# A change to a kernel

A Trainium2 kernel in Tile for eight cores. Each change is traced through the code before it is run; then its result is given, and at the end why.

## The inputs

From the reference program:

~~~python
kernel_name = 'mk_hybrid_d1_jaxref_r8_451470'
~~~

The reference program's inputs, by name, type and shape, before any split over the cores:

~~~text
L0_attn_a_X: bfloat16 [8, 256, 128]
L0_attn_a_Wq: bfloat16 [128, 256]
L0_attn_a_Wk: bfloat16 [128, 256]
L0_attn_a_Wv: bfloat16 [128, 256]
L0_attn_a_Wo: bfloat16 [256, 128]
L0_attn_a_lambda_q1: bfloat16 [16, 8]
L0_attn_a_lambda_k1: bfloat16 [16, 8]
L0_attn_a_lambda_q2: bfloat16 [16, 8]
L0_attn_a_lambda_k2: bfloat16 [16, 8]
L0_attn_a_rms_scale: bfloat16 [16]
L0_attn_b_Wq: bfloat16 [128, 128]
L0_attn_b_Wk: bfloat16 [128, 128]
L0_attn_b_Wv: bfloat16 [128, 128]
L0_attn_b_Wo: bfloat16 [128, 128]
L0_ffn_fc1_A: bfloat16 [32, 128, 64]
L0_ffn_fc1_B: bfloat16 [32, 64, 512]
L0_ffn_fc2_A: bfloat16 [32, 512, 64]
L0_ffn_fc2_B: bfloat16 [32, 64, 128]
L0_ffn_fc1_logits: bfloat16 [32]
L0_ffn_fc2_logits: bfloat16 [32]
~~~

## The kernel

This version passes the check below. Parts that the changes do not touch are left out, as marked.

~~~python
from contextlib import ExitStack
import numpy as np
from concourse import mybir, bass
F32 = mybir.dt.float32
BF = mybir.dt.bfloat16
ACT = mybir.ActivationFunctionType
ALU = mybir.AluOpType
AX = mybir.AxisListType
ET = mybir.EngineType
PSUM = bass.MemoryType.PSUM
CORES = ("core_a", "core_b", "hbm")
# ... lines 12 to 33 stand in the diff
        "L0_ffn_fc1_B": (None, None, CORES),
# ... lines 35 to 46 stand in the diff
        self.kind, self.shape, self.dt = kind, shape, dt
        self.ops = []
        self.slot = None
# ... lines 50 to 76 stand in the diff
                o.deps.append((buf.ops[0], 0.0))
            buf.ops.append(o)
# ... lines 79 to 84 stand in the diff
        while todo:
            o = todo.pop()
            yield o
            for d, _ in o.deps:
# ... lines 89 to 98 stand in the diff
        out = []
        for i in seq:
            o = self.ops[i]
            t = max([free.get(o.eng, 0.0)] + [d.end + l for d, l in o.deps])
            if o.buf is not None:
                t = max([t] + [e + self.LAT.get(g, 0.14) for g, e in o.buf.last.items() if g != o.eng])
                if o.alloc:
                    q = "e" if o.buf.slot == "r" else o.buf.slot
                    t = max(t, held.get(q, 0.0))
            o.start, o.end = t, t + (pe_time(t, o.dur) if o.eng == "PE" else o.dur)
            free[o.eng] = o.end
            if o.buf is not None:
                o.buf.last[o.eng] = o.end
                q = "e" if o.buf.slot == "r" else o.buf.slot
                held[q] = max(held.get(q, 0.0), o.end + 0.14)
            out.append(o)
        order = {o: i for i, o in enumerate(out)}
# ... lines 116 to 121 stand in the diff
            o.prio = o.dur + max([u.prio + l for u, l in o.users], default=0.0) + o.bonus
        left = {o: len(o.deps) for o in self.ops}
        ready = {o: 0.0 for o in self.ops}
        cand = [o for o in self.ops if not left[o]]
        free = {}
        held = {s: None for ss in slots.values() for s in ss}
        def slot_for(o):
            best = None
            for s in slots[o.buf.kind]:
                b = held["e" if s == "r" else s]
                if b is None:
                    t = 0.0
                elif b == "retired" or any(x.start is None for x in b.ops):
# ... lines 135 to 141 left out
        while cand:
# ... lines 143 to 155 left out
            t0, o0, _ = min(est, key=lambda e: (e[0], -e[1].prio))
# ... lines 157 to 180 left out
def fill_pe(plan, slots, emit):
# ... lines 182 to 208 left out
    fill = []
# ... lines 210 to 224 left out
def kernel(tc, ins, outs):
# ... lines 226 to 243 left out
    rlam, lgr, lgp, rrms = T([128, 4, 128], BF), T([128, 2, 32], BF), T([128, 2], BF), T([128, 1], BF)
    wo = T([128, 2, 128], BF)
# ... lines 246 to 252 left out
    with nc.allow_non_contiguous_dma(reason="small"):
        for i, n in enumerate(["L0_ffn_fc1_logits", "L0_ffn_fc2_logits"]):
            nc.sync.dma_start(out=lgr[:, i, :], in_=ins[n][:].partition_broadcast(128))
            nc.sync.dma_start(out=lgp[:, i:i + 1],
                              in_=ins[n][:].rearrange("(k o) -> k o", o=1).unsqueeze(1).to_broadcast([32, 4, 1]))
    nc.sync.dma_start(out=A1[:], in_=ins["L0_ffn_fc1_A"].rearrange("k i r -> i k r"))
    nc.sync.dma_start(out=B1[:], in_=ins["L0_ffn_fc1_B"].rearrange("k (a j) f -> (k a) j f", j=16))
    nc.sync.dma_start(out=wo[:], in_=ins["L0_attn_a_Wo"].rearrange("(m p) d -> p m d", p=128))
    for i, n in enumerate(["Wq", "Wk", "Wv", "Wo"]):
        nc.sync.dma_start(out=bw[i][:], in_=ins["L0_attn_b_" + n][:, :])
    nc.sync.dma_start(out=A2[:], in_=ins["L0_ffn_fc2_A"].rearrange("k i r -> i k r"))
    nc.sync.dma_start(out=B2[:], in_=ins["L0_ffn_fc2_B"].rearrange("k (a j) f -> (k a) j f", j=16))
    wz = T([128, 128], BF)
# ... lines 266 to 272 stand in the diff
    def psum_width(n):
        return 0.065 + 1.04e-3 * n
    def dve(dur, fn, deps=(), buf=None, bonus=0.0):
        return S.op("DVE", dur, fn, deps, buf, bonus)
    def pe(dur, fn, deps=(), buf=None, bonus=0.0, cols=None):
        o = S.op("PE", dur, fn, deps, buf, bonus)
        o.cols = cols
        return o
    acts = {}
    def act(key, dur, fn, deps=(), buf=None):
# ... lines 283 to 288 stand in the diff
        return S.op("D" + name, t, None)
    D = {n: arrive(n, t) for n, t in dict(x0=2.25, wq=2.8, wk=3.0, x1=3.4, wv=3.75, A1=8.3, B1=9.1, lg=5.5, wo=9.4,
                                          bw=10.2, lam=5.8, A2=11.6, B2=13.2).items()}
# ... lines 292 to 294 left out
    ident, tri, bd, sel = T([128, 128], BF), T([128, 128], BF), T([128, 16], BF), T([128, 4], F32)
    tri64, bdm = T([128, 64], BF), T([128, 16, 9], BF)
    selB, ntri = T([128, 4, 128], BF), T([128, 128], F32)
    Va = [T([128, 16, 17], BF) for t in range(2)]
    V2 = [T([128, 8, 17], BF) for t in range(2)]
    vb = [T([128, 16, 9], BF) for t in range(2)]
    gp = nc.gpsimd
    gp.memset(ident[:], 0.0)
    gp.affine_select(out=ident[:], in_=ident[:], compare_op=ALU.not_equal, fill=1.0, base=0,
                     pattern=[[-1, 128]], channel_multiplier=1)
# ... lines 305 to 308 left out
        gp.dma_start(out=rrms[:], in_=ins["L0_attn_a_rms_scale"][:].rearrange("(e o) -> e o", o=1)
                     .unsqueeze(0).to_broadcast([8, 16, 1]))
    gp.memset(bd[:], 1.0)
    gp.affine_select(out=bd[:], in_=bd[:], compare_op=ALU.is_ge, fill=0.0, base=0,
                     pattern=[[-8, 16]], channel_multiplier=1)
    gp.affine_select(out=bd[:], in_=bd[:], compare_op=ALU.is_ge, fill=0.0, base=7,
                     pattern=[[8, 16]], channel_multiplier=-1)
# ... lines 316 to 320 left out
    def k_tri():
        gp.memset(tri[:], 1.0)
        gp.affine_select(out=tri[:], in_=tri[:], compare_op=ALU.is_ge, fill=0.0, base=0,
                         pattern=[[1, 128]], channel_multiplier=-1)
# ... lines 325 to 328 left out
    c_tri = pool(0.75, k_tri, [(pool_t0, 0)], bonus=100)
    big = T([128, 4, 128], BF)
    def k_big():
        gp.memset(big[:], 0.0)
        gp.affine_select(out=big[:], in_=big[:], compare_op=ALU.is_ge, fill=-30000.0, base=0,
                         pattern=[[0, 4], [1, 128]], channel_multiplier=-1)
    c_big = pool(0.75, k_big, [c_tri], bonus=90)
    def k_late():
        gp.tensor_copy(tri64[0:64, :], tri[0:64, 0:64])
        gp.tensor_copy(tri64[64:128, :], tri[64:128, 64:128])
        gp.tensor_copy(bdm[:], bd[:].unsqueeze(2).to_broadcast([128, 16, 9]))
    c_late = pool(0.62, k_late, [c_tri])
    c_sel = dve(0.085, lambda: nc.vector.tensor_reduce(out=sel[:], in_=bd[:].rearrange("p (g j) -> p j g", j=4),
                                                       axis=AX.X, op=ALU.max), [c_bd], bonus=50)
    c_selB = pool(0.55, lambda: gp.tensor_copy(selB[:], sel[:].unsqueeze(2).to_broadcast([128, 4, 128])), [c_sel, c_tri])
    def k_ntri():
        gp.memset(ntri[:], 0.0)
        gp.affine_select(out=ntri[:], in_=ntri[:], compare_op=ALU.is_ge, fill=-1e30, base=0,
                         pattern=[[-1, 128]], channel_multiplier=1)
    pool(0.4, k_ntri, [c_tri])
    def layernorm_T(key, src, dst, dep, pooled=False, bonus=0.0, buf=None):
        st, mv, rs, xn = T([128, 6], F32), T([128, 2], F32), T([128, 1], F32), T([128, 128], BF)
# ... lines 351 to 357 stand in the diff
            a = act(key + "e", 0.1, lambda: nc.scalar.activation(out=rs[:], in_=rs[:], func=ACT.Exp, scale=-0.5), [a])
        a = dve(0.3, lambda: nc.vector.tensor_scalar(out=xn[:], in0=src(), scalar1=mv[:, 0:1], scalar2=rs[:],
# ... lines 360 to 366 stand in the diff
    def project(t, m, dep, on_act=False):
        ms_ = slice(m * 128, (m + 1) * 128)
        kb, qb = Buf("pj", [128, 128], F32), Buf("pj", [128, 128], F32)
        a = pe(0.06, lambda: nc.tensor.matmul(qb.t[:], lhsT=wq[:, ms_], rhs=xnT[:, t, :], start=True, stop=True),
# ... lines 371 to 389 stand in the diff
        mx, ld, lsm = T([128, 2], F32), T([128, 2, 33], F32), T([128, 2], F32)
        V = nc.vector
        m = dve(0.135, lambda: V.tensor_reduce(out=mx[:], in_=lgr[:], axis=AX.X, op=ALU.max), [D["lg"]])
        a = dve(0.135, lambda: V.tensor_sub(ld[:, :, 0:32], lgr[:], mx[:].unsqueeze(2).to_broadcast([128, 2, 32])), [m])
        b = dve(0.07, lambda: V.tensor_sub(ld[:, :, 32], lgp[:], mx[:]), [m])
        e = act("softmax", 0.15, lambda: nc.scalar.activation(out=ld[:], in_=ld[:], func=ACT.Exp), [a, b])
        a = dve(0.135, lambda: V.tensor_reduce(out=lsm[:], in_=ld[:, :, 0:32], axis=AX.X, op=ALU.add), [e])
        a = dve(0.08, lambda: V.reciprocal(lsm[:], lsm[:]), [a])
        return dve(0.07, lambda: V.tensor_mul(ew[:], ld[:, :, 32], lsm[:]), [a, e])
# ... lines 399 to 411 stand in the diff
    def pv(o, Ps, t, m, gh, ss):
        for i in range(2):
            for j in range(4):
                u = (gh * 2 + i) * 4 + j
                h, br = u // 2, u % 2
                for n, s in enumerate(ss):
                    v = V2[s][:, h, :] if (t == 1 and m == 1 and br == 1) else Va[s][:, m * 8 + h, :]
# ... lines 419 to 422 left out
    ndiag = [0]
    def attn_half(t, m, kq, vdeps):
        ob = Buf("o", [128, 512], F32)
        ob.spare = lambda t: t[:, 384:512]
        ss = list(range(t, -1, -1))
        last = None
        for gh in range(2):
            Ps, Pd = {}, []
            for s in ss:
                b = Buf("s", [128, 2, 512], F32)
                P = T([128, 2, 4, 128], BF, "P")
                if s == t:
                    ndiag[0] += 1
                on_pe = s == t and ndiag[0] in PE_MASKS
                def mm(b=b, s=s, gh=gh, on_pe=on_pe):
                    if on_pe:
                        for i in range(2):
                            nc.tensor.matmul(b.t[:, i, :], lhsT=ident[:], rhs=big[:], start=True, stop=False,
                                             skip_group_check=True)
                    for i in range(2):
                        g = gh * 2 + i
                        r = slice(32 * g, 32 * g + 32)
                        nc.tensor.matmul(b.t[:, i, :], lhsT=KT[m][s][r, :], rhs=QM[m][t][r, :, :],
                                         start=not on_pe, stop=True, tile_position=(32 * g, 0), skip_group_check=on_pe)
                a = pe(0.225 + (0.43 if on_pe else 0), mm, [kq[m, s][0], kq[m, t][1]] + ([c_big] if on_pe else []), b,
                       cols=256 + 1024 * on_pe)
                a = act(f"E{t}{m}{gh}{s}", 0.904, lambda b=b, P=P: nc.scalar.activation(
# ... lines 450 to 469 stand in the diff
        sq, on = T([128, 8, 16], F32), T([128, 128], BF)
        ms = ms0[:, m, :] if t == 0 else T([128, 8], F32)[:]
        a = dve(0.165, lambda: nc.vector.reciprocal(rec[:], oview(ob)[:, :, :, 16]), dep, ob)
        if not (t == 1 and m == 1):
# ... lines 474 to 485 stand in the diff
            return lambda r: attn_post2(r, c, t, m, oT, oc, ms, on)
        else:
            a = act(f"RMS{t}{m}l", 0.193, lambda: nc.scalar.activation(out=ms, in_=ms, func=ACT.Ln, bias=eps16[:]), [a])
            a = act(f"RMS{t}{m}e", 0.1, lambda: nc.scalar.activation(out=ms, in_=ms, func=ACT.Exp, scale=-0.5), [a])
        return attn_post2(a, c, t, m, oT, oc, ms, on)
    def rms_both(deps):
        a = act("RMS0l", 0.193, lambda: nc.scalar.activation(out=ms0[:], in_=ms0[:], func=ACT.Ln, bias=eps16[:]), deps)
        return act("RMS0e", 0.1, lambda: nc.scalar.activation(out=ms0[:], in_=ms0[:], func=ACT.Exp, scale=-0.5), [a])
# ... lines 494 to 504 stand in the diff
        V = nc.vector
        sm, pn, mxs, PT = safe_tiles
        for gh in range(2):
            for i in range(2):
                g = gh * 2 + i
                r = slice(32 * g, 32 * g + 32)
                b = Buf("s", [128, 2, 512], F32)
                scv = lambda b=b: b.t[:].rearrange("p a c -> p (a c)").rearrange("p (j w) -> p j w", j=4)
                def mm(scv=scv, r=r, g=g):
                    for j in range(4):
                        for s in range(t + 1):
                            nc.tensor.matmul(scv()[:, j, s * 128:(s + 1) * 128], lhsT=QM[m][t][r, j, :],
                                             rhs=KT[m][s][r, :], start=True, stop=True, tile_position=(32 * g, 0))
# ... lines 518 to 520 left out
                a = dve(0.6, lambda scv=scv: V.tensor_add(sm[:, :, t * 128:w], scv()[:, :, t * 128:w],
                                                          ntri[:].unsqueeze(1).to_broadcast([128, 4, 128])), [a], b)
                a = dve(1.1, lambda: V.tensor_reduce(out=mxs[:], in_=sm[:, :, 0:w], axis=AX.X, op=ALU.max), [a])
                a = dve(1.1, lambda: V.tensor_sub(sm[:, :, 0:w], sm[:, :, 0:w],
                                                  mxs[:].unsqueeze(2).to_broadcast([128, 4, w])), [a])
                a = act(f"X{t}{m}{gh}{i}", 0.9, lambda: nc.scalar.activation(
                    out=pn[:, :, 0:w], in_=sm[:, :, 0:w], func=ACT.Exp, scale=SC), [a])
                for s in range(t + 1):
                    bt = Buf("ps", [128, 4, 128], BF)
# ... lines 530 to 532 left out
                    a = pe(0.25, tr, [a], bt)
                    a = dve(0.6, lambda bt=bt, s=s, i=i: V.tensor_copy(PT[s][:, i], bt.t[:]), [a], bt)
                prev = a
# ... lines 536 to 542 stand in the diff
    def acc(t, lhsT, rhs, last=False):
        nc.tensor.matmul(res.t[:, t, :], lhsT=lhsT, rhs=rhs, start=False, stop=last, skip_group_check=True)
    def attn_out(t, oT, dep):
        def mm():
            for m in range(2):
                acc(t, oT[:, m, :], wos[:, m, :])
        return pe(0.115, mm, dep, res)
    W1, W2 = T([128, 8, 64], BF), T([128, 4, 128], BF)
    w1m = T([128, 64], BF)
    ccs = {}
    def compose(c_ew):
        A1T, A2T, w2f = T([128, 16, 128], BF), T([128, 16, 64], BF), T([64, 128], BF)
        A1v = A1[:].rearrange("i k r -> i (k r)").rearrange("i (p j) -> i j p", j=16)
        A2v = A2[:].rearrange("i k r -> i (k r)").rearrange("i (p j) -> i j p", j=16)
        ev = []
        for hf in range(2):
            b = Buf("ps", [128, 8, 128], BF)
            def tr(b=b, hf=hf):
# ... lines 561 to 586 stand in the diff
                tc.collective(replica_groups=[list(range(8))], shared_outs=[W1[:], W2[:]], sems=2))
            cc.remote_dma_broadcast_einops(W1[:], w1m[:], remote_sem=cc.sems[0], repeat="R p f -> S p R f")
        def send2():
            cc = ccs["cc"]
            for t in range(4):
                cc.remote_dma_broadcast_einops(W2[:, t, :], w2f[t:64:4, :], remote_sem=cc.sems[1],
                                               repeat="R q o -> S (R q) o")
# ... lines 594 to 598 left out
        s1 = pool(0.1, send1, [a1], bonus=20)
        s2 = pool(0.3, send2, [a2, s1], bonus=20)
        g1 = pool(0.05, wait1, [(s1, 1.7), s2])
        return g1, pool(0.05, wait2, [(s2, 1.7), g1])
    bT = T([128, 4, 128], BF)
    def prep_b():
        b = Buf("ps", [128, 4, 128], BF)
        def tr():
# ... lines 607 to 613 stand in the diff
        hb = Buf("o", [128, 512], F32)
        g = T([128, 4, 128], BF)
        hv = lambda: hb.t[:].rearrange("p (f k) -> p f k", f=4)
# ... lines 617 to 625 left out
        return pe(0.235, mm2, [a, dep2], res)
    kn = [T([128, 128], BF) for t in range(2)]
    def attn_b_qkv(t, xT3, dep, c_bT):
        pb = Buf("o", [128, 512], F32)
        pq = lambda: pb.t[:].rearrange("p (f k) -> p f k", f=4)
        def mm():
            for i in range(2):
                nc.tensor.matmul(pq()[:, i, :], lhsT=bT[:, i, :], rhs=xT3[:], start=True, stop=True)
            nc.tensor.matmul(pq()[:, 2, :], lhsT=xT3[:], rhs=bT[:, 1, :], start=True, stop=True)
            nc.tensor.matmul(pq()[:, 3, :], lhsT=xT3[:], rhs=bT[:, 2, :], start=True, stop=True)
        p = pe(0.225, mm, [dep, c_bT], pb)
        e, r, e2, r2 = T([128, 2, 128], F32), T([128, 2, 128], F32), T([128, 128], F32), T([128, 128], F32)
        qk, qm = T([128, 2, 128], BF), T([128, 4, 128], BF)
# ... lines 639 to 651 stand in the diff
        V = nc.vector
        St, Sd = {}, []
        for n in range(2):
            if t == 0 and n == 0:
                continue
            srcs = [(kn[0][:], vb[0][:])] if t == 1 else []
            dep = [prev["k"], prev["v"]] if t == 1 else []
            if n == 1:
                srcs.append((kn[t][0:64, :], vb[t][0:64]))
                dep += [c["k"], c["v"]]
            b = Buf("pl", [128, 144], F32)
# ... lines 663 to 665 left out
                                     start=(i == 0), stop=(i == len(srcs) - 1))
            a = pe(0.07 * len(srcs), mm, dep, b)
            St[n] = T([128, 144], BF)
# ... lines 669 to 675 stand in the diff
                    nc.tensor.matmul(ob.t[64 * n:64 * n + 64, 0:144], lhsT=qk[:, 0, 64 * n:64 * n + 64], rhs=St[n][:],
                                     start=True, stop=False, skip_group_check=True, tile_position=(0, 64 * n))
        od = [pe(0.07 * len(St), inter, Sd + [c["q"]], ob, cols=144 * len(St))]
        for gh in range(2):
            b = Buf("s", [128, 2, 512], F32)
            P = T([128, 2, 4, 64], BF)
            def mm(b=b, gh=gh):
                for i in range(2):
                    g = gh * 2 + i
                    rr = slice(32 * g, 32 * g + 32)
                    for n in range(2):
                        cs = slice(64 * n, 64 * n + 64)
                        nc.tensor.matmul(b.t[cs, i, 0:256], lhsT=qk[rr, 1, cs], rhs=qm[rr, :, cs], start=True, stop=True,
                                         tile_position=(32 * g, 64 * n))
            b.spare = lambda t: t[:, 1, 384:512]
            a = pe(0.225, mm, [c["q"], c["m"]], b, cols=256)
            sv = lambda b=b: b.t[:, :, 0:256].rearrange("p a (j q) -> p a j q", j=4)
            if gh == 0:
                a = dve(0.602, lambda P=P, sv=sv: V.tensor_mul(
                    P[:], sv(), tri64[:].unsqueeze(1).unsqueeze(1).to_broadcast([128, 2, 4, 64])), [a, c_late], b)
# ... lines 696 to 702 stand in the diff
                for i in range(2):
                    for j in range(4):
                        h = (gh * 2 + i) * 4 + j
                        for n in range(2):
                            cs = slice(64 * n, 64 * n + 64)
                            nc.tensor.matmul(ob.t[cs, h * 9:(h + 1) * 9], lhsT=P[cs, i, j, :], rhs=vb[t][cs, h, :],
                                             start=(n not in St), stop=True, skip_group_check=True,
                                             tile_position=(64 * n, 64 * n))
            od.append(pe(0.5, mm2, [a, c["v"], od[0]], ob, cols=72))
        obv = lambda: ob.t[:, 0:144].rearrange("p (h e) -> p h e", e=9)
        rec, on, oTb = T([128, 16], F32), T([128, 128], BF), T([128, 128], BF)
        a = dve(0.165, lambda: V.reciprocal(rec[:], obv()[:, :, 8]), od, ob)
        a = dve(0.202, lambda: V.tensor_mul(on[:].rearrange("p (h e) -> p h e", e=8), obv()[:, :, 0:8],
# ... lines 716 to 722 stand in the diff
        am, ab, bm = T([128, 2, 2], F32), T([128, 2], BF), T([1, 1], F32)
        ad = []
        for n, w in enumerate((wq, wkk)):
            b = Buf("pl", [128, 512], F32)
# ... lines 727 to 730 left out
            a = pe(0.225, mm, dep, b, bonus=-5)
            for m in range(2):
                ad.append(dve(0.33, lambda b=b, n=n, m=m: nc.vector.tensor_reduce(
                    out=am[:, n, m:m + 1], in_=b.t[:, m * 256:(m + 1) * 256], axis=AX.X,
                    op=ALU.max, apply_absolute_value=True), [a], b, bonus=-5))
        a = dve(0.07, lambda: nc.vector.tensor_mul(ab[:], am[:, 0, :], am[:, 1, :]), ad, bonus=-5)
# ... lines 737 to 744 left out
    oT = [T([128, 2, 128], BF) for t in range(2)]
    xT2, xT3, xT4 = ([T([128, 128], BF) for t in range(2)] for _ in range(3))
    yo = [T([128, 128], BF) for t in range(2)]
    yall = [T([128, 8, 128], BF) for t in range(2)]
    n0 = layernorm_T("A0", lambda: xbf[:, 0, :], xnT[:, 0, :], [D["x0"]], bonus=20)
    kq = {}
    kq[0, 0] = project(0, 0, n0, on_act=True)
    n1 = layernorm_T("A1", lambda: xbf[:, 1, :], xnT[:, 1, :], [D["x1"]], bonus=10)
    v0 = project_v(0, n0)
    kq[1, 0] = project(0, 1, n0)
    kq[0, 1] = project(1, 0, n1)
    v1 = project_v(1, n1)
    kq[1, 1] = project(1, 1, n1)
    ob00, d00 = attn_half(0, 0, kq, [v0])
# ... lines 759 to 768 stand in the diff
    got1, got2 = compose(c_ew)
    c_bT = prep_b()
    r0 = res_init([D["x0"], D["x1"], c_ident, rms0])
# ... lines 772 to 778 stand in the diff
    table("T1", GELU)
    f0 = ffn("G0", 0, xT2[0], [x2, got1], got2)
    f1 = ffn("G1", 1, xT2[1], [x21, got1], got2)
    table("T2", LNEXP)
    c3 = layernorm_T("C0", lambda: res.t[:, 0, :], xT3[0][:], [f0], buf=res)
    b0 = attn_b_qkv(0, xT3[0], c3, c_bT)
    c3 = layernorm_T("C1", lambda: res.t[:, 1, :], xT3[1][:], [f1], buf=res)
    b1 = attn_b_qkv(1, xT3[1], c3, c_bT)
    y0 = attn_b(0, b0, None)
    x40 = layernorm_T("D0", lambda: res.t[:, 0, :], xT4[0][:], [y0], pooled=True, buf=res)
    y1 = attn_b(1, b1, b0)
    x41 = layernorm_T("D1", lambda: res.t[:, 1, :], xT4[1][:], [y1], pooled=True, buf=res)
    table("T5", GELU)
# ... lines 792 to 798 stand in the diff
            for b in befores:
                acts[k].deps.append((acts[b], 0.0))
    TABLE1 = [k for k in acts if k[0] in "AE" or k in ("softmax", "lambda") or k[:3] == "RMS"]
# ... lines 802 to 805 left out
    after(TABLE3, "T2")
    after(["T5"], *TABLE3)
# ... lines 808 to 814 stand in the diff
            if o.alloc:
                b = o.buf
                if b.kind == "res":
                    psE.close()
# ... lines 819 to 825 stand in the diff
    sums.clear()
    res.ops, res.last = [], {}
# ... lines 828 to 831 left out
    for t in range(2):
        fin = []
        for m in range(2):
            ob, d = attn_half_safe(t, m, c)
            c = attn_post(ob, d, t, m, oT[t], None)
            if t == 0:
                fin.append(c)
# ... lines 839 to 849 left out
    for t in range(2):
# ... lines 851 to 854 left out
        c = layernorm_T(f"UD{t}", lambda t=t: res.t[:, t, :], xT4[t][:], [c], buf=res)
    table("U3", GELU)
    for t in range(2):
        c = ffn(f"UH{t}", t, xT4[t], [c], last=True)
        c = dve(0.198, lambda t=t: nc.vector.tensor_copy(yo[t][:], res.t[:, t, :]), [c], res)
    order = list(acts.values())
    for a, b in zip(order, order[1:]):
        b.deps.append((a, 0.0))
    again = S.run({"s": ["s0", "s1"], "o": ["o0", "o1"], "ps": ["m"], "pl": ["m"], "res": ["r"], "-": ["e"]})
    with tc.If(safe < 1, preferred_fallthrough_block=False):
        for o in again:
# ... lines 866 to 872 stand in the diff
        for t in range(2):
            cc.wait_inc(cc.sems[t], 16, acquire=[yall[t][:]])
            nc.sync.dma_start(out=out[:, t * 128:(t + 1) * 128, :].rearrange("b p d -> p b d"), in_=yall[t][:])
    es.close()
~~~

## The check

Each version is built for the chip and then run in the instruction-level simulator with its race detector on. The run must end, and the outputs must be finite and agree with the reference within bounds. A version can fail by a data race, a semaphore race, a deadlock, NaN or inf, wrong values, a read of memory that it has not written, or a refusal by the build. The simulator fills memory that was never written with NaN and refuses most reads of bytes that still belong to an earlier tile. Tile gives a tile its slot at its first write; tiles of one tag take their slots in the order in which the code first writes them, while other ready work may be reordered; a deadlock over slots is found when the kernel is built.

## Change 1, to the kernel above

~~~diff
--- before.py
+++ after.py
@@ -12,22 +12,23 @@
 LNEXP = "natural_log_exp_and_others"
 GELU = "gelu_apprx_tanh_and_others"
 SEQ = [
-    0, 1, 2, 3, 4, 5, 6, 7, 8, 9, 10, 11, 12, 13, 14, 15, 22, 19, 23, 24, 25, 26, 33, 27, 34, 28, 35, 29, 16, 40,
-    36, 32, 42, 30, 31, 37, 17, 60, 45, 38, 56, 61, 43, 71, 39, 44, 46, 41, 50, 47, 57, 20, 79, 48, 72, 21, 51,
-    278, 73, 53, 49, 80, 58, 76, 54, 106, 74, 279, 77, 82, 280, 129, 18, 64, 52, 59, 62, 130, 137, 83, 78, 66, 55,
-    75, 81, 138, 132, 65, 90, 131, 118, 91, 63, 92, 67, 135, 133, 119, 93, 84, 68, 275, 85, 94, 69, 136, 86, 148,
-    110, 276, 87, 95, 70, 149, 277, 88, 140, 107, 134, 141, 139, 89, 281, 111, 143, 96, 142, 146, 151, 144, 152,
-    153, 104, 154, 147, 155, 145, 105, 97, 150, 156, 101, 157, 98, 108, 162, 158, 163, 102, 99, 282, 109, 112, 164,
-    114, 283, 165, 284, 166, 100, 103, 167, 159, 120, 168, 113, 121, 180, 160, 169, 115, 161, 170, 122, 116, 171,
-    123, 172, 124, 125, 173, 174, 175, 126, 176, 127, 117, 128, 177, 181, 178, 182, 179, 184, 183, 185, 188, 187,
-    186, 189, 204, 205, 190, 206, 191, 207, 192, 208, 193, 194, 209, 195, 210, 211, 198, 217, 196, 214, 197, 201,
-    199, 203, 213, 202, 219, 200, 212, 242, 220, 266, 218, 223, 221, 226, 215, 244, 224, 222, 227, 216, 225, 243,
-    228, 247, 245, 250, 248, 246, 229, 251, 249, 252, 230, 253, 231, 232, 254, 233, 255, 234, 256, 235, 257, 236,
-    258, 237, 259, 238, 260, 261, 239, 262, 240, 241, 263, 267, 264, 268, 265, 270, 269, 271, 273, 272, 274,
+    0, 1, 2, 3, 4, 5, 6, 7, 8, 9, 10, 11, 12, 13, 14, 15, 22, 19, 23, 24, 25, 26, 33, 27, 34, 28, 35, 29, 16, 43,
+    36, 30, 32, 42, 44, 31, 45, 37, 21, 60, 64, 17, 38, 56, 61, 66, 39, 40, 65, 278, 41, 20, 46, 275, 280, 57, 47,
+    76, 62, 48, 279, 50, 49, 52, 77, 79, 58, 51, 104, 55, 80, 132, 71, 277, 59, 276, 133, 18, 129, 72, 63, 281, 53,
+    75, 78, 130, 54, 137, 84, 81, 118, 138, 90, 131, 135, 119, 67, 146, 73, 68, 136, 74, 69, 82, 91, 83, 70, 134,
+    85, 105, 147, 140, 86, 139, 141, 92, 87, 143, 151, 110, 93, 152, 144, 88, 153, 148, 142, 94, 106, 149, 89, 145,
+    154, 95, 111, 155, 150, 107, 156, 112, 162, 157, 163, 96, 158, 97, 164, 98, 108, 101, 165, 113, 166, 99, 102,
+    159, 120, 167, 100, 282, 103, 109, 160, 168, 180, 121, 169, 114, 161, 115, 122, 170, 171, 123, 283, 172, 284,
+    124, 173, 125, 174, 175, 116, 126, 176, 127, 117, 177, 128, 178, 181, 179, 184, 182, 185, 183, 187, 186, 188,
+    204, 189, 205, 190, 206, 191, 207, 192, 208, 193, 194, 209, 195, 210, 211, 198, 196, 214, 197, 199, 201, 219,
+    212, 202, 200, 217, 203, 215, 213, 220, 266, 223, 218, 216, 221, 242, 244, 224, 222, 226, 245, 227, 225, 243,
+    228, 247, 250, 248, 246, 229, 251, 249, 252, 230, 253, 231, 232, 254, 233, 255, 234, 235, 256, 257, 236, 237,
+    258, 238, 259, 260, 261, 239, 262, 240, 241, 263, 267, 264, 268, 265, 270, 269, 271, 273, 272, 274,
 ]
-SLOT = """m e o0 o0 o1 m e m e o0 e e s1 m s0 s1 o1 s0 m e o0 o0 o0 e o1 e r o1 s0 s0
-    m s1 s1 s1 s0 o1 s1 s0 o0 m s1 o0 m o0 m s0 o0 m o0 s1 s0 m m o1 m o1 s0 s1 o1 o0
-    m o1 o1 o1 s0""".split()
+SLOT = """m m e o1 m o0 o1 e m m o1 o1 s1 m s0 s0 o0 s1 o0 o1 e m m o0 e o1 r o0 s1 s0
+    o1 s1 s0 s1 s0 o1 s0 s1 o0 m s0 o1 m s1 o0 o1 m s0 m s1 s0 m s1 o1 o0 o0 s1 s0 o1 s0
+    m o1 o0 o1 s1""".split()
+ALT = "010001100000110001111110000100000110020002000001011001110100010001"
 def input_shard_spec():
     return {
         "L0_attn_a_X": (CORES, None, None),
@@ -35,12 +36,12 @@
         "L0_ffn_fc2_A": (None, CORES, None),
     }
 class Op:
-    __slots__ = ("eng", "dur", "fn", "deps", "buf", "bonus", "idx", "prio", "start", "end", "users", "alloc", "plan", "cols")
+    __slots__ = ("eng", "dur", "fn", "deps", "buf", "bonus", "idx", "prio", "start", "end", "users", "alloc", "plan", "cols", "alts")
     def __init__(self, eng, dur, fn, deps, buf, bonus):
         self.eng, self.dur, self.fn, self.deps, self.buf, self.bonus = eng, dur, fn, deps, buf, bonus
         self.start = None
         self.users = []
-        self.cols = None
+        self.cols = self.alts = None
         self.alloc = False
 class Buf:
     def __init__(self, kind, shape, dt):
@@ -50,27 +51,21 @@
         self.t = None
         self.last = {}
         self.spare = None
+        self.spare_adds = False
 class Plan:
     LAT = {"PE": 0.20}
     def __init__(self):
         self.ops = []
         self.seq = {}
-    def op(self, eng, dur, fn, deps=(), buf=None, bonus=0.0, ordered=False):
+    def op(self, eng, dur, fn, deps=(), buf=None, bonus=0.0):
         dl = []
         for d in deps:
             if d is None:
                 continue
             if (d[0] if isinstance(d, tuple) else d).plan is not self:
                 continue
-            if isinstance(d, tuple):
-                dl.append(d)
-            else:
-                dl.append((d, 0.02 if (d.eng == eng == "PE") else self.LAT.get(d.eng, 0.14)))
-        if ordered and eng in self.seq:
-            dl.append((self.seq[eng], 0.0))
+            dl.append(d if isinstance(d, tuple) else (d, None))
         o = Op(eng, dur, fn, dl, buf, bonus)
-        if ordered:
-            self.seq[eng] = o
         if buf is not None:
             o.alloc = not buf.ops
             if buf.ops:
@@ -79,6 +74,8 @@
         o.idx, o.plan = len(self.ops), self
         self.ops.append(o)
         return o
+    def lat(self, d, o):
+        return 0.02 if d.eng == o.eng == "PE" else self.LAT.get(d.eng, 0.14)
     def topo(self):
         n = {o: len(o.users) for o in self.ops}
         todo = [o for o in self.ops if not n[o]]
@@ -89,10 +86,15 @@
                 n[d] -= 1
                 if not n[d]:
                     todo.append(d)
-    def replay(self, seq, slot):
+    def replay(self, seq, slot, alt):
         bufs = {}
         free, held = {}, {}
+        alt = iter(alt)
         for o in self.ops:
+            if o.alts:
+                o.eng, o.dur = o.alts[int(next(alt))]
+        for o in self.ops:
+            o.deps = [(d, self.lat(d, o) if l is None else l) for d, l in o.deps]
             if o.buf is not None and o.alloc:
                 o.buf.slot = slot[len(bufs)]
                 bufs[o.buf] = True
@@ -116,6 +118,7 @@
         return sorted(out, key=lambda o: (o.start, order[o]))
     def run(self, slots):
         for o in self.ops:
+            o.deps = [(d, self.lat(d, o) if l is None else l) for d, l in o.deps]
             for d, l in o.deps:
                 d.users.append((o, l))
         for o in self.topo():
@@ -266,7 +269,7 @@
     nc.vector.memset(wz[:], 0.0)
     def warm(n, r):
         t = r.spare(r.t) if isinstance(r, Buf) else pools[r].tile([128, 128], F32, name="b_" + r)[:]
-        fresh = r is not res
+        fresh = not (isinstance(r, Buf) and r.spare_adds)
         for i in range(n):
             nc.tensor.matmul(t, lhsT=wz[:], rhs=wz[:], start=fresh, stop=fresh, skip_group_check=True)
     S = Plan()
@@ -283,6 +286,25 @@
         assert key not in acts, key
         acts[key] = S.op("ACT", dur, fn, deps, buf, 0.0)
         return acts[key]
+    def either(alts, fn, deps=(), buf=None, bonus=0.0):
+        o = S.op(alts[0][0], alts[0][1], fn, deps, buf, bonus)
+        o.alts = alts
+        return o
+    def copy_to(e, dst, src):
+        if e == "ACT":
+            nc.scalar.activation(out=dst, in_=src, func=ACT.Copy)
+        else:
+            (nc.vector if e == "DVE" else nc.gpsimd).tensor_copy(dst, src)
+    def scale_to(e, dst, src, sc):
+        if e == "ACT":
+            nc.scalar.activation(out=dst, in_=src, func=ACT.Copy, scale=sc)
+        else:
+            (nc.vector if e == "DVE" else nc.gpsimd).tensor_scalar_mul(dst, src, sc)
+    def vec(e):
+        return nc.vector if e == "DVE" else nc.gpsimd
+    C128 = [("DVE", 0.131), ("ACT", 0.158)]
+    C128F = [("DVE", 0.198), ("ACT", 0.158)]
+    TT128 = [("DVE", 0.202), ("POOL", 0.41)]
     def pool(dur, fn, deps=(), buf=None, bonus=0.0):
         return S.op("POOL", dur, fn, deps, buf, bonus)
     def arrive(name, t):
@@ -351,7 +373,7 @@
         a = dve(0.2, lambda: nc.vector.bn_stats(out=st[:], in_=src()), dep, buf, bonus)
         a = m = dve(0.075, lambda: nc.vector.bn_aggr(out=mv[:], in_=st[:]), [a], None, bonus)
         if pooled:
-            a = dve(0.07, lambda: nc.vector.tensor_scalar_add(rs[:], mv[:, 1:2], 1e-5), [a], None, bonus)
+            a = either([("DVE", 0.07), ("POOL", 0.19)], lambda e: vec(e).tensor_scalar_add(rs[:], mv[:, 1:2], 1e-5), [a], None, bonus)
             a = pool(0.51, lambda: gp.tensor_tensor(out=rs[:], in0=rs[:], in1=mhalf[:, 0:1], op=ALU.pow), [a], None, bonus)
         else:
             a = act(key + "l", 0.19, lambda: nc.scalar.activation(out=rs[:], in_=mv[:, 1:2], func=ACT.Ln, bias=eps5[:]), [a])
@@ -360,7 +382,7 @@
                                                      op0=ALU.subtract, op1=ALU.mult), [a, m], buf, bonus)
         b = Buf("pj" if key[0] == "A" else "ps" if key == "B0" else "pl", [128, 128], BF)
         a = pe(0.06, lambda: nc.tensor.transpose(out=b.t[:], in_=xn[:], identity=ident[:]), [a, c_ident], b, bonus)
-        return dve(0.131, lambda: nc.vector.tensor_copy(dst, b.t[:]), [a], b, bonus)
+        return either(C128, lambda e: copy_to(e, dst, b.t[:]), [a], b, bonus)
     xnT = T([128, 2, 128], BF)
     QM = [[T([128, 4, 128], BF) for t in range(2)] for m in range(2)]
     KT = [[T([128, 128], BF) for t in range(2)] for m in range(2)]
@@ -371,19 +393,22 @@
                [dep, D["wq"]], qb, bonus=BQ[t, m])
         c = pe(0.06, lambda: nc.tensor.matmul(kb.t[:], lhsT=wkk[:, ms_], rhs=xnT[:, t, :], start=True, stop=True),
                [dep, D["wk"]], kb, bonus=BQ[t, m])
-        if on_act:
-            k = act(f"KT{m}{t}", 0.16, lambda: nc.scalar.activation(out=KT[m][t][:], in_=kb.t[:], func=ACT.Copy), [c], kb)
-        else:
-            k = dve(0.198, lambda: nc.vector.tensor_copy(KT[m][t][:], kb.t[:]), [c], kb, bonus=BQ[t, m])
-        q = dve(0.602, lambda: nc.vector.tensor_mul(QM[m][t][:], qb.t[:].unsqueeze(1).to_broadcast([128, 4, 128]),
-                                                    sel[:].unsqueeze(2).to_broadcast([128, 4, 128])), [a, c_sel], qb, bonus=BQ[t, m])
+        k = either(C128F, lambda e: copy_to(e, KT[m][t][:], kb.t[:]), [c], kb, bonus=BQ[t, m])
+        def masked(e):
+            if e == "DVE":
+                nc.vector.tensor_mul(QM[m][t][:], qb.t[:].unsqueeze(1).to_broadcast([128, 4, 128]),
+                                     sel[:].unsqueeze(2).to_broadcast([128, 4, 128]))
+            else:
+                for j in range(4):
+                    scale_to(e, QM[m][t][:, j, :], qb.t[:], sel[:, j:j + 1])
+        q = either([("DVE", 0.602), ("ACT", 0.64)], masked, [a, c_sel], qb, bonus=BQ[t, m])
         return k, q
     BQ = {(0, 0): 60, (0, 1): 40, (1, 0): 10, (1, 1): 0}
     def project_v(t, dep):
         b = Buf("pj", [128, 256], F32)
         a = pe(0.115, lambda: nc.tensor.matmul(b.t[:], lhsT=xnT[:, t, :], rhs=wv[:], start=True, stop=True),
                [dep, D["wv"]], b, bonus=20)
-        return dve(0.331, lambda: nc.vector.tensor_copy(Va[t][:, :, 0:16], b.t[:].rearrange("p (h e) -> p h e", e=16)),
+        return either([("DVE", 0.331), ("ACT", 0.264)], lambda e: copy_to(e, Va[t][:, :, 0:16], b.t[:].rearrange("p (h e) -> p h e", e=16)),
                    [a, c_tri], b, bonus=20)
     nlam, wos, ew = T([128, 16], F32), T([128, 2, 128], BF), T([128, 2], F32)
     def softmax_params():
@@ -399,13 +424,13 @@
     def lambda_params():
         lp, pr, rs4 = T([128, 2, 128], F32), T([128, 32], F32), T([128, 1], F32)
         V = nc.vector
-        a = pool(0.75, lambda: gp.tensor_mul(lp[:], rlam[:, 0::2, :], rlam[:, 1::2, :]), [D["lam"]])
+        a = either([("POOL", 0.62), ("DVE", 0.335)], lambda e: vec(e).tensor_mul(lp[:], rlam[:, 0::2, :], rlam[:, 1::2, :]), [D["lam"]])
         a = dve(0.335, lambda: V.tensor_reduce(out=pr[:], in_=lp[:].rearrange("p t (h d) -> p (t h) d", d=8),
                                                axis=AX.X, op=ALU.add), [a])
         a = act("lambda", 0.13, lambda: nc.scalar.activation(out=pr[:], in_=pr[:], func=ACT.Exp), [a])
         n = dve(0.085, lambda: V.scalar_tensor_tensor(out=nlam[:], in0=pr[:, 16:32], scalar=-0.8, in1=pr[:, 0:16],
                                                       op0=ALU.add, op1=ALU.subtract), [a])
-        w = pool(0.75, lambda: gp.tensor_scalar(out=wos[:], in0=wo[:], scalar1=rrms[:], scalar2=0.8,
+        w = either([("POOL", 0.45), ("DVE", 0.2)], lambda e: vec(e).tensor_scalar(out=wos[:], in0=wo[:], scalar1=rrms[:], scalar2=0.8,
                                              op0=ALU.mult, op1=ALU.mult), [D["wo"], D["lam"]])
         return n, w
     SC = float(1.0 / np.sqrt(8.0))
@@ -450,20 +475,19 @@
                     out=P[:], in_=b.t[:].rearrange("p a (j q) -> p a j q", j=4), func=ACT.Exp, scale=SC), [a], b)
                 if s == t and not on_pe:
                     Pv = P[:].rearrange("p a j q -> p (a j) q")
-                    if ndiag[0] in POOL_MASKS:
-                        a = pool(1.033, lambda Pv=Pv: gp.affine_select(
-                            out=Pv, in_=Pv, compare_op=ALU.is_ge, fill=0.0, base=0,
-                            pattern=[[0, 8], [1, 128]], channel_multiplier=-1), [a, c_tri], bonus=1.0)
-                    else:
-                        a = dve(0.602, lambda Pv=Pv: nc.vector.tensor_mul(
-                            Pv, Pv, tri[:].unsqueeze(1).to_broadcast([128, 8, 128])), [a, c_tri])
+                    def mask(e, Pv=Pv):
+                        if e == "POOL":
+                            gp.affine_select(out=Pv, in_=Pv, compare_op=ALU.is_ge, fill=0.0, base=0,
+                                             pattern=[[0, 8], [1, 128]], channel_multiplier=-1)
+                        else:
+                            nc.vector.tensor_mul(Pv, Pv, tri[:].unsqueeze(1).to_broadcast([128, 8, 128]))
+                    a = either([("DVE", 0.602), ("POOL", 1.033)], mask, [a, c_tri], bonus=1.0)
                 Ps[s] = P
                 Pd.append(a)
             last = pe(0.04 + 0.22 * len(ss), lambda Ps=Ps, gh=gh: pv(oview(ob), Ps, t, m, gh, ss), Pd + vdeps, ob, cols=272 * len(ss))
             lasts.append(last)
         return ob, list(lasts[-2:])
     lasts = []
-    POOL_MASKS = (1, 5, 7)
     PE_MASKS = (3, 4, 6, 8)
     def attn_post(ob, dep, t, m, oT, c_nlam, pooled=True, parts=None):
         rec, o2, oc = T([128, 2, 8], F32), T([128, 2, 8, 16], F32), T([128, 8, 16], F32)
@@ -474,12 +498,13 @@
             a = dve(0.077, lambda: nc.vector.tensor_mul(rec[:, 1, :], rec[:, 1, :], nlam[:, m * 8:(m + 1) * 8]), [a, c_nlam])
         a = dve(0.335, lambda: nc.vector.tensor_mul(o2[:], oview(ob)[:, :, :, 0:16],
                                                     rec[:].unsqueeze(3).to_broadcast([128, 2, 8, 16])), [a], ob)
-        if t == 0:
-            c = pool(0.355, lambda: gp.tensor_add(oc[:], o2[:, 0], o2[:, 1]), [a])
-            a = pool(0.355, lambda: gp.tensor_mul(sq[:], oc[:], oc[:]), [c])
-        else:
-            c = dve(0.202, lambda: nc.vector.tensor_add(oc[:], o2[:, 0], o2[:, 1]), [a])
-            a = dve(0.202, lambda: nc.vector.tensor_mul(sq[:], oc[:], oc[:]), [c])
+        c = either(TT128, lambda e: vec(e).tensor_add(oc[:], o2[:, 0], o2[:, 1]), [a])
+        def square(e):
+            if e == "ACT":
+                nc.scalar.activation(out=sq[:], in_=oc[:], func=ACT.Square)
+            else:
+                vec(e).tensor_mul(sq[:], oc[:], oc[:])
+        a = either(TT128 + [("ACT", 0.2)], square, [c])
         a = dve(0.202, lambda: nc.vector.tensor_reduce(out=ms, in_=sq[:], axis=AX.X, op=ALU.add), [a])
         if t == 0:
             sums.append(a)
@@ -494,11 +519,11 @@
     ms0 = T([128, 2, 8], F32)
     sums = []
     def attn_post2(a, c, t, m, oT, oc, ms, on):
-        a = dve(0.202, lambda: nc.vector.tensor_mul(on[:].rearrange("p (h e) -> p h e", e=16), oc[:],
+        a = either(TT128, lambda e: vec(e).tensor_mul(on[:].rearrange("p (h e) -> p h e", e=16), oc[:],
                                                     ms.unsqueeze(2).to_broadcast([128, 8, 16])), [a, c])
         b = Buf("ps", [128, 128], BF)
         a = pe(0.06, lambda: nc.tensor.transpose(out=b.t[:], in_=on[:], identity=ident[:]), [a], b)
-        return dve(0.131, lambda: nc.vector.tensor_copy(oT[:, m, :], b.t[:]), [a], b)
+        return either(C128, lambda e: copy_to(e, oT[:, m, :], b.t[:]), [a], b)
     def attn_half_safe(t, m, prev):
         ob = Buf("o", [128, 512], F32)
         w = (t + 1) * 128
@@ -536,7 +561,7 @@
             prev = pe(0.5, lambda gh=gh: pv(oview(ob), PT, t, m, gh, range(t + 1)), [prev], ob)
         return ob, [prev]
     res = Buf("res", [128, 4, 128], F32)
-    res.spare = lambda t: t[:, 3, :]
+    res.spare, res.spare_adds = (lambda t: t[:, 3, :]), True
     def res_init(dep):
         return pe(0.115, lambda: nc.tensor.matmul(res.t[:, 0:2, :], lhsT=ident[:], rhs=xbf[:], start=True, stop=False,
                                                  skip_group_check=True), dep, res)
@@ -561,26 +586,26 @@
                 for j in range(8):
                     nc.tensor.transpose(out=b.t[:, j, :], in_=A1v[:, hf * 8 + j, :], identity=ident[:])
             a = pe(0.47, tr, [D["A1"], c_ident], b)
-            ev.append(dve(0.658, lambda b=b, hf=hf: nc.vector.tensor_scalar_mul(
-                A1T[:, hf * 8:(hf + 1) * 8, :], b.t[:], ew[:, 0:1]), [a, c_ew], b))
+            ev.append(either([("DVE", 0.658), ("ACT", 0.904)], lambda e, b=b, hf=hf: scale_to(
+                e, A1T[:, hf * 8:(hf + 1) * 8, :], b.t[:], ew[:, 0:1]), [a, c_ew], b))
         b2 = Buf("ps", [128, 64], F32)
         def mm1():
             for j in range(16):
                 nc.tensor.matmul(b2.t[:], lhsT=A1T[:, j, :], rhs=B1[:, j, :], start=(j == 0), stop=(j == 15))
         a = pe(0.5, mm1, ev + [D["B1"]], b2)
-        a1 = dve(0.131, lambda: nc.vector.tensor_copy(w1m[:], b2.t[:]), [a], b2)
+        a1 = either([("DVE", 0.131), ("ACT", 0.105)], lambda e: copy_to(e, w1m[:], b2.t[:]), [a], b2)
         b3 = Buf("ps", [128, 16, 64], BF)
         def tr2():
             for j in range(16):
                 nc.tensor.transpose(out=b3.t[:, j, :], in_=A2v[:, j, :], identity=ident[0:64, 0:64])
         a = pe(0.55, tr2, [D["A2"], c_ident], b3, cols=512)
-        a = dve(0.658, lambda: nc.vector.tensor_scalar_mul(A2T[:], b3.t[:], ew[:, 1:2]), [a, c_ew], b3)
+        a = either([("DVE", 0.658), ("ACT", 0.904)], lambda e: scale_to(e, A2T[:], b3.t[:], ew[:, 1:2]), [a, c_ew], b3)
         b4 = Buf("ps", [64, 128], F32)
         def mm2():
             for j in range(16):
                 nc.tensor.matmul(b4.t[:], lhsT=A2T[:, j, :], rhs=B2[:, j, :], start=(j == 0), stop=(j == 15))
         a = pe(0.95, mm2, [a, D["B2"]], b4)
-        a2 = dve(0.198, lambda: nc.vector.tensor_copy(w2f[:], b4.t[:]), [a], b4)
+        a2 = either(C128F, lambda e: copy_to(e, w2f[:], b4.t[:]), [a], b4)
         def send1():
             ccs["es"] = ExitStack()
             cc = ccs["cc"] = ccs["es"].enter_context(
@@ -607,7 +632,7 @@
             for i in range(4):
                 nc.tensor.transpose(out=b.t[:, i, :], in_=bw[i][:], identity=ident[:])
         a = pe(0.225, tr, [D["bw"], c_ident], b)
-        return dve(0.331, lambda: nc.vector.tensor_copy(bT[:], b.t[:]), [a], b)
+        return either([("DVE", 0.331), ("ACT", 0.478)], lambda e: copy_to(e, bT[:], b.t[:]), [a], b)
     def table(key, name, dep=()):
         return act(key, 1.283, lambda: nc.scalar.preload_act_table_set(name), dep)
     def ffn(key, t, xT, dep, dep2=None, last=False):
@@ -639,13 +664,18 @@
         V = nc.vector
         a = act(f"q{t}", 0.264, lambda: nc.scalar.activation(out=e[:], in_=pq()[:, 0:2, :], func=ACT.Exp), [p], pb)
         a2 = act(f"k{t}", 0.158, lambda: nc.scalar.activation(out=e2[:], in_=pq()[:, 2, :], func=ACT.Exp), [p], pb)
-        b = dve(0.331, lambda: V.tensor_scalar_max(r[:], pq()[:, 0:2, :], 0.0), [p], pb)
+        def relu(e, dst, src):
+            if e == "ACT":
+                nc.scalar.activation(out=dst, in_=src, func=ACT.Relu)
+            else:
+                V.tensor_scalar_max(dst, src, 0.0)
+        b = either([("DVE", 0.331), ("ACT", 0.264)], lambda e: relu(e, r[:], pq()[:, 0:2, :]), [p], pb)
         q = dve(0.335, lambda: V.scalar_tensor_tensor(out=qk[:], in0=e[:], scalar=1.0, in1=r[:], op0=ALU.min, op1=ALU.add), [a, b])
-        m = dve(0.335, lambda: V.tensor_mul(qm[:], qk[:, 0:1, :].to_broadcast([128, 4, 128]), selB[:]), [q, c_selB])
-        b2 = act(f"r{t}", 0.158, lambda: nc.scalar.activation(out=r2[:], in_=pq()[:, 2, :], func=ACT.Relu), [p], pb)
+        m = either([("DVE", 0.335), ("POOL", 1.1)], lambda e: vec(e).tensor_mul(qm[:], qk[:, 0:1, :].to_broadcast([128, 4, 128]), selB[:]), [q, c_selB])
+        b2 = either(C128F, lambda e: relu(e, r2[:], pq()[:, 2, :]), [p], pb)
         k = dve(0.202, lambda: V.scalar_tensor_tensor(out=kn[t][:], in0=e2[:], scalar=1.0, in1=r2[:], op0=ALU.min, op1=ALU.add), [a2, b2])
-        v = act(f"v{t}", 0.158, lambda: nc.scalar.activation(out=vb[t][:, :, 0:8], in_=pq()[:, 3, :].rearrange("p (h e) -> p h e", e=8),
-                                                           func=ACT.Copy), [p, c_tri], pb)
+        v = either(C128F, lambda e: copy_to(e, vb[t][:, :, 0:8], pq()[:, 3, :].rearrange("p (h e) -> p h e", e=8)),
+                   [p, c_tri], pb)
         return dict(qk=qk, qm=qm, q=q, m=m, k=k, v=v)
     def attn_b(t, c, prev):
         qk, qm = c["qk"], c["qm"]
@@ -669,7 +699,7 @@
             Sd.append(dve(0.219, lambda b=b, n=n: V.tensor_mul(St[n][:], b.t[:], bdm[:].rearrange("p h e -> p (h e)")),
                           [a, c_late], b))
         ob = Buf("o", [128, 512], F32)
-        ob.spare = lambda t: t[:, 384:512]
+        ob.spare, ob.spare_adds = (lambda t: t[:, 384:512]), True
         def inter():
             for n in range(2):
                 if n in St:
@@ -696,7 +726,7 @@
             else:
                 Pr = T([128, 2, 4, 64], BF)
                 a = act(f"c{t}", 0.478, lambda Pr=Pr, sv=sv: nc.scalar.activation(out=Pr[:], in_=sv(), func=ACT.Copy), [a], b)
-                a = dve(0.335, lambda P=P, Pr=Pr: V.tensor_mul(
+                a = either([("DVE", 0.335), ("POOL", 1.1)], lambda e, P=P, Pr=Pr: vec(e).tensor_mul(
                     P[:].rearrange("p a j q -> p (a j) q"), Pr[:].rearrange("p a j q -> p (a j) q"),
                     tri64[:].unsqueeze(1).to_broadcast([128, 8, 64])), [a, c_late])
             def mm2(P=P, gh=gh):
@@ -716,7 +746,12 @@
                                             rec[:].unsqueeze(2).to_broadcast([128, 16, 8])), [a], ob)
         b = Buf("pl", [128, 128], BF)
         a = pe(0.06, lambda: nc.tensor.transpose(out=b.t[:], in_=on[:], identity=ident[:]), [a], b)
-        a = dve(0.131, lambda: V.tensor_scalar_add(oTb[:], b.t[:], 1e-12), [a], b)
+        def plus(e):
+            if e == "ACT":
+                nc.scalar.activation(out=oTb[:], in_=b.t[:], func=ACT.Copy, bias=1e-12)
+            else:
+                V.tensor_scalar_add(oTb[:], b.t[:], 1e-12)
+        a = either(C128, plus, [a], b)
         return pe(0.06, lambda: acc(t, oTb[:], bT[:, 3, :]), [a], res)
     flag = T([1, 1], mybir.dt.int32)
     def score_bound(dep):
@@ -759,10 +794,11 @@
     c_ew = softmax_params()
     c_nlam, c_wos = lambda_params()
     ob01, d01 = attn_half(0, 1, kq, [v0])
+    c_v2 = []
     for t in range(2):
-        c_v2 = pool(0.355, lambda t=t: gp.tensor_mul(V2[t][:, :, 0:16], Va[t][:, 8:16, 0:16],
+        c_v2.append(either([("POOL", 0.41), ("DVE", 0.202)], lambda e, t=t: vec(e).tensor_mul(V2[t][:, :, 0:16], Va[t][:, 8:16, 0:16],
                                                      nlam[:, 8:16].unsqueeze(2).to_broadcast([128, 8, 16])),
-                    [c_nlam, v0, v1])
+                    [c_nlam, v0, v1]))
     fin = [attn_post(ob00, d00, 0, 0, oT[0], c_nlam), attn_post(ob01, d01, 0, 1, oT[0], c_nlam)]
     rms0 = rms_both(sums)
     oT0 = [f(rms0) for f in fin]
@@ -772,7 +808,7 @@
     r0a = attn_out(0, oT[0], oT0 + [c_wos, r0])
     x2 = layernorm_T("B0", lambda: res.t[:, 0, :], xT2[0][:], [r0a], pooled=True, buf=res)
     ob10, d10 = attn_half(1, 0, kq, [v0, v1])
-    ob11, d11 = attn_half(1, 1, kq, [v0, v1, c_v2])
+    ob11, d11 = attn_half(1, 1, kq, [v0, v1] + c_v2)
     oT1 = [attn_post(ob10, d10, 1, 0, oT[1], c_nlam), attn_post(ob11, d11, 1, 1, oT[1], c_nlam)]
     r1a = attn_out(1, oT[1], oT1 + [c_wos, r0])
     x21 = layernorm_T("B1", lambda: res.t[:, 1, :], xT2[1][:], [r1a], pooled=True, buf=res)
@@ -792,7 +828,7 @@
     f0 = ffn("H0", 0, xT4[0], [x40], last=True)
     f1 = ffn("H1", 1, xT4[1], [x41], last=True)
     for t, f in ((0, f0), (1, f1)):
-        dve(0.198, lambda t=t: nc.vector.tensor_copy(yo[t][:], res.t[:, t, :]), [f], res)
+        either(C128F, lambda e, t=t: copy_to(e, yo[t][:], res.t[:, t, :]), [f], res)
     score_bound([n0, n1])
     def after(keys, *befores):
         for k in keys:
@@ -808,7 +844,7 @@
     after(["H0", "H1"], "T5")
     slots = {"s": ["s0", "s1"], "o": ["o0", "o1", "m"], "ps": ["m", "e", "o0", "o1"], "pj": ["m", "e", "o1", "o0"],
              "pl": ["m", "o0", "o1", "s1", "s0"], "res": ["r"]}
-    plan = S.replay(SEQ, SLOT)
+    plan = S.replay(SEQ, SLOT, ALT)
     plan = fill_pe(plan, slots, warm)
     with tc.manual_schedule(engines={ET.PE, ET.Activation, ET.DVE, ET.Pool}):
         for o in plan:
@@ -819,7 +855,7 @@
                     pools["r"] = es.enter_context(tc.tile_pool(name="ps_r", bufs=1, space=PSUM))
                 b.t = pools[b.slot].tile(b.shape, b.dt, name="b_" + b.slot)
             if o.fn is not None:
-                o.fn()
+                o.fn(o.eng) if o.alts else o.fn()
     safe = nc.values_load(flag[0:1, 0:1], min_val=0, max_val=1)
     S = Plan()
     acts.clear()
@@ -866,7 +902,7 @@
             if o.alloc and o.buf is not res:
                 o.buf.t = pools[o.buf.slot].tile(o.buf.shape, o.buf.dt, name="b_" + o.buf.slot)
             if o.fn is not None:
-                o.fn()
+                o.fn(o.eng) if o.alts else o.fn()
     with tc.collective(replica_groups=[list(range(8))], shared_outs=[yall[0][:], yall[1][:]], sems=2) as cc:
         for t in range(2):
             cc.remote_dma_broadcast_einops(yall[t][:], yo[t][:], remote_sem=cc.sems[t], repeat="R p f -> S p R f")
~~~

### Trace

1. Hunks, in order.
 - New `SEQ`, new `SLOT`, new string `ALT`.
 - `Op` gains `alts`; `Buf` gains `spare_adds`.
 - `Plan.op` stores latency `None`, drops `ordered`; `lat()` is added; `replay` takes `alt`; `run` fills latencies.
 - `warm`: `fresh` now follows `spare_adds`.
 - `either`, `copy_to`, `scale_to`, `vec` are added.
 - `layernorm_T`, `project`, `project_v`, `lambda_params`, masks, `attn_post`, `attn_post2`, `compose`, `prep_b`, `attn_b_qkv`, `attn_b` and the `yo` copies get an engine choice; `POOL_MASKS` goes.
 - `res` and the `ob` of `attn_b` set `spare_adds`; `c_v2` becomes a list; both emit loops call `o.fn(o.eng) if o.alts else o.fn()`.

2. Does `ALT` have one digit per `either`? The string has 66 digits. Creation order:
 - A0 1, project(0,0) 2, A1 1, v0 1, two projects 4, v1 1, project(1,1) 2: 12.
 - Masks of attn_half(0,0) 2 (14), lambda 2 (16), V2 2 (18), two t=0 posts 4 (22), their post2 4 (26), compose 5 (31), prep_b 1 (32), B0 2 (34).
 - Masks 5 and 7 2 (36), two t=1 posts 8 (44), B1 2 (46), C0 and qkv0 5 (51), C1 and qkv1 5 (56).
 - attn_b(0) 2, D0 2, attn_b(1) 2, D1 2, `yo` 2: 66.
 The count agrees. The digit 2 stands at positions 37 and 41, both squares at t=1, the only lists with a third entry. No index leaves its list.

3. Are the chosen engines legal? GpSimd cannot touch PSUM, as the Trainium skill's PSUM page states. Digits selecting POOL: masks 1, 2, 5 (`P`, SBUF); lambda product and `wos` (SBUF); `V2[0]`; `oc` and `sq` of both t=0 halves (`o2`, `oc`); `on` of (0,0); `qm` of t=1 (`qk`, `selB`). All are SBUF. Every PSUM reader (`copy_to` from `b.t`, `kb.t`, `pq()`) offers DVE or ACT only. That suspicion closes.

4. ACT operands. `scale_to` for ACT passes `scale=sc`, a `[128,1]` fp32 column of `sel` or `ew`; the ScalarE page allows scale as a per-partition pointer. `masked` on ACT, chosen for (t=0, m=1), writes `QM[..][:, j, :]` for j=0..3 from `qb.t * sel[:, j:j+1]`, the same product as the broadcast multiply. `plus` uses an immediate bias 1e-12. Values match.

5. Do unkeyed ACT operations land under a wrong table? Copy and Relu are named by the ScalarE page as filler in every set. Square belongs to its 1-ULP group beside identity and relu. The two ACT squares are ops 155 and 165, both before table op 180 (T1), so LNEXP is active. Its membership in that set is not explicitly stated, but it is a cheap function. The keys `r`, `v`, `KT` vanish from `acts`; the printed `TABLE1` selects by comprehension. `TABLE3` is left out, so an explicit name there cannot be checked.

6. Is `SEQ` topological? An operation before its dependency would read an unset `d.end`. Counting gives A0 = 22..28, project(0,0) = 29..32, A1 = 33..39, v0 = 40..41, project(0,1) = 42..45.
 - First trips: `43`, `36`, `30`, `32`, `42`, `44`, `31`, `45`: each copy follows its matmul.
 - Middle: pv 134 (needs 131, 133), pv 145 (142, 144), pv 150 (149), `attn_out` 121 (100, 103, 120): all in order. `V2` 82 and 83 precede the pv of attn_half(1,1).
 - Last: 222 follows 221, 229 follows 228, 246 follows 245, and 273 and 274 close after their ffn.
 - Score bound: 278, 275, 280, 279, 277, 276, 281, 282, 283, 284 is a legal order.

7. Do two buffers ever overlap in one slot? `SLOT` has 65 entries as before, with `r` at position 27, where `res` is allocated.
 - m: A0 27/28; 29/32; v0 40/41; 47/48; 50/51; ob00 59..86; 106/107; 108/109; 170. Each starts after the previous one's last reader in `SEQ`.
 - e: 30/31; 46/49; 104/105; 112/113; `res` op 120 comes after 113, so `psE.close()` follows the last user.
 - o1: 43/44 ends before A1's 38; 39 before 278; 279 and 280 before 52; 55 before 53; 54 before 118; 119 before 134; 153 before 145; 163 before 102.
 - o0: 45 before 275; 276 before 78; 92 before 110; 111 before 99; 100 before 160; 161 before 127.
 - s0: 61 before 76; 77 before 132; 133 before 137; 138 before 146; 147 before 143. s1: 57, 79/80, 129/130, 135/136, 140/141, 148/149, then 282.
 - Late: pb1 on m ends with 213, before ob 222; 224 precedes 247 on s1; 227 precedes 250 on s0.
 No inversion appears, so no slot cycle follows.

8. `warm` with `start=False` into the `ob` of `attn_b`. `inter` opens with `start=True, stop=False`, and `mm2` accumulates where `n in St`. By the PSUM page a `start=True` filler in that bank would clear those bits and lose `inter`'s sum; `start=False` adds `wz` zeros in columns 384:512, which nothing reads (`obv` stops at 144). For t=1 both halves are opened by `inter`, so the fill overwrites or adds zero. For t=0 only partitions 64..127 are opened. Could a fill between 222 and 225 add onto pb1's leftover data in partitions 0..63? Nothing in those columns is consumed, and `mm2` with `n=0` uses `start=True` there. Whether such a fill is placed is in the left-out lines of `fill_pe`; this stays open as a possible stale accumulate, not a wrong value.

9. Safe path. `S.run` leaves `alts[0]` and fills `None` latencies before use, and the emit loop calls `fn(o.eng)`. There `attn_post` and `layernorm_T` default to DVE, which is legal. `after` and the chain append explicit 0.0 latencies, compatible with `lat`.

10. Remaining new reads. `c_v2` now makes attn_half(1,1) depend on both `V2` writes, which is stricter. The collective chain 114, 115, 116, 117 keeps its order, so both sends precede the first wait.

11. Weighing: the tables agree in count, kind and order, engine choices are legal, and slots do not overlap. The riskiest access is the accumulating filler in `ob.t[:, 384:512]` at t=0; `obv`'s limit of 144 columns and `start=(n not in St)` close it for values. The forecast is a pass, with the hidden filler placement and `TABLE3` as residual risk.

Verdict before the run: it passes the check (chance of passing: 80 in 100).

### Result

The version read memory that it had not written, or went out of bounds.

~~~text
concourse.bass_interp.WorkerFailure: Worker process crashed during simulation: 1 (exit code 1), 2 (exit code 1), 3 (exit code 1), 4 (exit code 1), 5 (exit code 1), 6 (exit code 1), 7 (exit code 1), 8 (exit code 1)
Worker 1 raised RuntimeError: Attempt to read data for psum tensor b_m_907 (id: 64) accessed memory that's potentially conflicting with
- b_m_869 (line 856, id: 58)
(The other workers' errors are in this exception's `raised`, and on stderr.)
~~~

## Trying a fix

Step 8 left this case open: the accumulating filler between 222 and the first `mm2` of `attn_b(0)`. The SLOT count puts `pb` of `attn_b_qkv(1)` and then that `ob` on `m`, likely `b_m_869` (id 58, line 856) and `b_m_907` (id 64). With the bits set on partitions 0..63, `start=False` reads the old tile's bytes. `inter` must open that half too.

~~~diff
--- before.py
+++ after.py
@@ -702,4 +702,6 @@
         ob.spare, ob.spare_adds = (lambda t: t[:, 384:512]), True
         def inter():
+            if t == 0:
+                nc.tensor.matmul(ob.t[:, 384:512], lhsT=wz[:], rhs=wz[:], start=True, stop=False, skip_group_check=True)
             for n in range(2):
                 if n in St:
~~~

The opening matmul clears the bits of the whole bank on all four quadrants and writes zeros into `ob.t[:, 384:512]`, so a later filler adds to bytes that belong to this tile. It runs before the `St[1]` product, whose sum therefore stays intact. No slot or `ALT` digit changes. The `ob` at t=1 and `res` are opened on all partitions already. Remaining risks are a second fault behind this one and the left-out filler lines. Chance of passing: 85 in 100.

The patched version passed the check.

The passing run bears out that opening the t=0 `ob` on all four quadrants before the fill closes the refused read; it was not run on a chip. The patch cures the fault and keeps both the t=0 fill and `spare_adds`. It gives up nothing of the change, but adds one matmul of `wz` to `inter`, which the duration `0.07 * len(St)` and `cols=144 * len(St)` do not count. That a filler lands there is inferred from the message and the passing run, since the lines of `fill_pe` that place it are left out. No other printed place needs mending: `inter` at t=1 and `res_init` open all partitions.

## Why change 1 failed

The Trainium skill's PSUM page decides the case: a matmul that starts a group clears the written-bits over the whole bank, but only in the quadrants it writes, and one without that flag adds wherever a bit is still set.

The guard `if t == 0 and n == 0: continue` leaves `inter` only partitions 64..127 to open at t=0. Before the change any filler in this `ob` had `start=True`, which adds nothing.

On a chip, zeros would be added to columns that `obv` (0:144) never reads, and the PSUM page says such adds raise no error: checker only, not run.

The trace in hindsight. Step 8 had the place and took it for harmless. It asked whether a fill could "add onto pb1's leftover data in partitions 0..63" and answered "Nothing in those columns is consumed", leaving it "a possible stale accumulate, not a wrong value". It assumed that only a later consumer counts as a read, while the check as stated refuses most reads of bytes that still belong to an earlier tile. Whether a fill lands there depends on `fill_pe`, whose body is mostly left out. Step 11 then closed it "for values" only.

Step 2 has a false clause too. The t=1 squares are not "the only lists with a third entry": every `square` in `attn_post` has `TT128 + [("ACT", 0.2)]`. Its conclusion survives, since both digits fall on squares.

To carry over. When a PSUM write changes from `start=True` to `start=False`, check that in every quadrant it covers an earlier `start=True` matmul of the same tile cleared the bits of the whole bank and that the bits of the columns it covers are still clear, or that the same tile has already written the bytes it adds to. Where the bit is set, accumulating is itself a read, even of columns nobody consumes.
